# A change to a kernel

A Trainium2 kernel in raw Bass for eight cores. Each change is traced through the code before it is run; then its result is given, and at the end why.

## The inputs

The reference program's inputs, by name, type and shape, before any split over the cores:

~~~text
x: float32 [8, 512, 256]
ctx_1024: float32 [8, 1024, 256]
mask_BxSxS2_if1: int32 [8, 512, 1024]
L0_xattn_w_q: float32 [256, 256]
L0_xattn_b_q: float32 [256]
L0_xattn_w_k: float32 [256, 256]
L0_xattn_b_k: float32 [256]
L0_xattn_w_v: float32 [256, 256]
L0_xattn_b_v: float32 [256]
L0_xattn_w_o: float32 [256, 256]
L0_xattn_b_o: float32 [256]
L0_ffn_w_gate: float32 [704, 256]
L0_ffn_w_up: float32 [704, 256]
L0_ffn_w_down: float32 [256, 704]
~~~

## The kernel

This version passes the check below. Parts that the changes do not touch are left out, as marked.

~~~python
import numpy as np
def build(nc, io):
    from concourse import mybir
    from contextlib import ExitStack
    f32, bf16, i32 = mybir.dt.float32, mybir.dt.bfloat16, mybir.dt.int32
    ALU, ACT, AX = mybir.AluOpType, mybir.ActivationFunctionType, mybir.AxisListType
    P = 128
    D = io["b_v"].shape[1]
    TT = io["x"].shape[0] * io["x"].shape[2] // D
    S = TT * P
    S2 = io["mask"].shape[2] // 2
    H, DK = 16, 16
    KT = S2 // P
    DC = D // P
    HM = P // DK
    MT = H // HM
    PAR = 2
    GH = P // 32
    HALVES = 2
    QUARTERS = 4
    TH = TT // HALVES
    SH = S // HALVES
    G = HALVES * MT
    SETS = G * KT
    RING = 6
    NPROB = 3
    BLK = 16
    I = io["w_gate_up"].shape[2] // DC
    IK = io["w_down"].shape[1] // D
    IP = IK * P
    FINE = ((0, 256), (256, 256), (512, I - 512))
    WIDE = ((0, 3 * P), (3 * P, I - 3 * P))
    EPS = 1e-5
    NEG = -1e9
    ROOM = 40.0
    SCALE = DK ** -0.5
    MAGIC = 1.5 * 2.0 ** 22
    UNIT = 1.5 * 2.0 ** 22
    QSTEPS = 9
    UNTIE = 1.0 - 2.0 ** -22
    WPIECE = 704
    NWP = DC * 2 * I // WPIECE
    DPIECE = IK * D // 2
    WARM = 6
    BANKM = 7
    EARLY = {17: [("op", 0)], 18: [("op", 1)], 22: [("tq", 0)], 23: [("tq", 1)], 25: [("gu", 0, 0)], 27: [("gu", 0, 1)], 29: [("gu", 0, 2)]}
    FLAG_AT = 24
    LOOKS = {3: 0, 4: 1, 5: 2, 6: 3}
    SQUARES = {1: 0, 2: 1}
    AHEAD = {2: 2, 3: 3}
    def pieces(again, t):
        return FINE if again or t == 0 else WIDE
    TAIL = [(("gu", 1, 0), (4, 5)), (("op", 2), (AHEAD[2],)), (("op", 3), (AHEAD[3],)), (("gu", 1, 1), (0, 1)),
            (("th", 0, 0), (7,)), (("th", 0, 1), (6,)), (("th", 0, 2), (7,)), (("dn", 0), (6,)), (("tq", 2), (2,)), (("tq", 3), (3,)),
            (("gu", 2, 0), (4, 5)), (("gu", 2, 1), (0, 1)), (("gu", 3, 0), (2, 3)), (("th", 1, 0), (7,)), (("th", 1, 1), (6,)),
            (("dn", 1), (4,)), (("gu", 3, 1), (6, 7)), (("th", 2, 0), (5,)), (("th", 2, 1), (0,)), (("dn", 2), (1,)),
            (("th", 3, 0), (2,)), (("th", 3, 1), (3,)), (("dn", 3), (4,))]
    BY_ACT = [("gu", 1, 0), ("less", 2), ("op", 2), ("less", 3), ("op", 3), ("gu", 1, 1), ("th", 0, 0), ("th", 0, 1), ("th", 0, 2),
              ("absx", 2), ("absx", 3), ("dn", 0), ("tq", 2), ("tq", 3), ("abs", 1, 0, 2), ("gu", 2, 0), ("gu", 2, 1),
              ("gu", 3, 0), ("th", 1, 0), ("th", 1, 1), ("abs", 2, 0, 2), ("abs", 3, 0, 1), ("dn", 1), ("gu", 3, 1), ("th", 2, 0), ("th", 2, 1),
              ("abs", 3, 1, 2), ("dn", 2), ("th", 3, 0), ("th", 3, 1), ("dn", 3)]
    BY_POOL = [(0, 0), (0, 1), (0, 2), (1, 0), (1, 1), (2, 0), (2, 1), (3, 0)]
    BY_DVE = [(3, 1)]
    ADDED = [0, 1, 2]
    ABS = [st[1:] for st in BY_ACT if st[0] == "abs"]
    FIRST = [st for t in sorted(EARLY) for st in EARLY[t]]
    REDO = [st for t in range(TT) for st in [("op", t), ("tq", t)] + [("gu", t, ch) for ch in range(len(FINE))] + [("th", t, 0), ("th", t, 1), ("dn", t)]]
    F_STEPS = [(0,) + st for st in FIRST] + [(0,) + st for st, _ in TAIL] + [(1,) + st for st in REDO]
    FI = {st: k for k, st in enumerate(F_STEPS)}
    F_BANKS = [(BANKM,)] * len(FIRST) + [b for _, b in TAIL] + [(k % 8,) for k in range(len(REDO))]
    EARLIER = [[max((j for j in range(k) if b in F_BANKS[j]), default=None) for b in F_BANKS[k]] for k in range(len(F_STEPS))]
    GUS = [st for st in F_STEPS if st[1] == "gu"]
    WIDES = [st for st in GUS if len(F_BANKS[FI[st]]) == 2]
    DONE = len(FIRST) + len(TAIL)
    LAST = (0, "dn", 3)
    def chunks_in(st):
        if st[0]:
            return ((0, 1), (2,))[st[3]]
        return (st[3],)
    def blocks_in(st):
        if st[0]:
            return ((0, 1, 2, 3), (4, 5))[st[3]]
        if st[2] == 0:
            return (2 * st[3], 2 * st[3] + 1)
        return ((0, 1, 2), (3, 4, 5))[st[3]]
    with ExitStack() as ctx:
        def sb(name, shape, dt=f32):
            return ctx.enter_context(nc.sbuf_tensor(name, shape, dt))
        def pb(name, shape, dt=f32):
            return ctx.enter_context(nc.psum_tensor(name, shape, dt))
        def sem(name):
            return ctx.enter_context(nc.semaphore(name))
# ... lines 93 to 111 left out
        bsh = sb("bsh", [P, HALVES, MT, 2])
        v_aug = sb("v_aug", [P, KT, H, DK + 1])
        prob = sb("prob", [P, NPROB, GH, 512])
        oT, oden, oc = sb("oT", [P, 512]), sb("oden", [P, 16]), sb("oc", [P, SH])
        on = sb("on", [P, MT, S])
# ... lines 117 to 119 left out
        g_max, g_den = sb("g_max", [P, 2]), sb("g_den", [P, 2])
        g_v = mask_in[:, 0:2, :].rearrange("p t s -> p (t s)").bitcast(f32).rearrange("p (k e) -> p k e", k=KT)
        x2, xq = sb("x2", [P, TT, D]), sb("xq", [P, TT, D])
        y = xn
# ... lines 124 to 132 left out
        score = pb("score", [P, RING, 512])
        o_ps, bankM = pb("o_ps", [P, 512]), pb("bankM", [P, 512])
        def f_bank_of(k, n=0):
            u = F_BANKS[k][n]
            return score[:, u, :] if u < RING else (o_ps, bankM)[u - RING][:]
        x_loaded = [sem(f"x_loaded{u}") for u in range(HALVES)]
        ctx_loaded = [sem(f"ctx_loaded{u}") for u in range(3)]
# ... lines 140 to 147 left out
        xt_filled, xt_kept = sem("xt_filled"), sem("xt_kept")
        k_filled, k_kept, k_squared = sem("k_filled"), sem("k_kept"), sem("k_squared")
        q_filled, q_squared, q1_squared, qz_ready = (sem(n) for n in ("q_filled", "q_squared", "q1_squared", "qz_ready"))
        k1_filled, k1_kept, k1_squared, xt1_kept = sem("k1_filled"), sem("k1_kept"), sem("k1_squared"), sem("xt1_kept")
        n_filled, n_taken, diag_ready, b_filled, b_ready = (sem(n) for n in ("n_filled", "n_taken", "diag_ready", "b_filled", "b_ready"))
        v_filled, v_taken = sem("v_filled"), sem("v_taken")
        qk_done, exp_done, pv_done, o_free, o_norm = (sem(n) for n in ("qk_done", "exp_done", "pv_done", "o_free", "o_norm"))
        wgu_ready, wd_ready, w_rounded, w_scaled = (sem(n) for n in ("wgu_ready", "wd_ready", "w_rounded", "w_scaled"))
        mask_seen, flagcol_ready, fl_filled, flag_ready = (sem(n) for n in ("mask_seen", "flagcol_ready", "fl_filled", "flag_ready"))
# ... lines 157 to 166 left out
        def f_freed(eng, k):
            gu = F_STEPS[k][1] == "gu"
            eng.wait_ge(f_taken if gu else f_copied, sum((st[1] == "gu") == gu for st in F_STEPS[:k + 1]))
        def piece(k):
            if k < NWP:
                n, lo, raw, dst = WPIECE, k * WPIECE, wgu_raw, wguT[:].rearrange("p c n -> p (c n)")
                b = lo // BLK
            else:
                n, lo, raw, dst = DPIECE, (k - NWP) * DPIECE, wd_raw, wdT[:].rearrange("p k n -> p (k n)")
                b = (NWP * WPIECE + lo) // BLK
            return b, n // BLK, raw[:, lo:lo + n], dst[:, lo:lo + n]
        def blocks_of(ap):
            return ap.rearrange("p (k e) -> p k e", e=BLK)
        def each(ap):
            return ap.unsqueeze(2).to_broadcast([P, ap.shape[1], BLK])
        def v_bank(kt):
            if kt < 2:
                return score[:, 4 + kt, 0:D]
            return bankM[:, D * (kt % 2):D * (kt % 2 + 1)]
        def stand(eng):
            eng.sem_inc(passed, 1)
        def alone(eng, s, value):
            eng.wait_ge(s, value)
            stand(eng)
        def flag_of(eng):
            alone(eng, flag_ready, 1)
            return eng.value_load(flag_word[0:1, 0:1], min_val=0, max_val=1)
        @block.sync
        def _(sp):
            def load(dst, src, s):
                sp.dma_start(dst, src).then_inc(s, 16)
# ... lines 198 to 206 left out
            def load_gate_up(u):
                cols = slice(DC * I * u, DC * I * (u + 1))
                load(wgu_raw[:, cols], io["w_gate_up"][u], wgu_loaded[u])
# ... lines 210 to 217 left out
            for t in range(TT):
                if t in ADDED:
                    sp.wait_ge(y_added, t + 1)
                else:
                    f_freed(sp, FI[(0, "dn", t)])
                sp.dma_start(out[:, t, :], y[:, t, :]).then_inc(y_stored, 16)
# ... lines 224 to 226 left out
            with sp.If(flag > 0):
                alone(sp, pv_done, SETS)
                for t in range(TT):
                    alone(sp, g_kept, H * t + 1)
# ... lines 231 to 253 left out
            def inv_std(var, out, added, ready, n):
                nc.gpsimd.tensor_scalar(out, var, EPS, None, ALU.add).then_inc(added, 1)
                pool.wait_ge(added, n + 1)
                nc.gpsimd.tensor_tensor(out, out, neghalf[:].to_broadcast([P, out.shape[1]]), ALU.pow).then_inc(ready, 1)
            def scale_weight(k):
                b, nb, raw, _ = piece(k)
                pool.wait_ge(w_rounded, k + 1)
                nc.gpsimd.tensor_tensor(blocks_of(raw), blocks_of(raw), each(wsc[:, b:b + nb]), ALU.mult).then_inc(w_scaled, 1)
# ... lines 262 to 273 left out
            def factors(u):
                ts = slice(TH * u, TH * u + TH)
                pool.wait_ge(mv2_ready, TH * u + TH)
                inv_std(mv2[:, ts, 1], rstd2[:, ts], eps2_added, rstd2_ready, u)
                pool.wait_ge(rstd2_ready, u + 1)
                nc.gpsimd.tensor_tensor(rscale[:, ts, :], rfac[:].unsqueeze(1).to_broadcast([P, TH, 2]),
                                        rstd2[:, ts].unsqueeze(2).to_broadcast([P, TH, 2]), ALU.mult).then_inc(rscale_ready, 1)
            def scaled_back(n):
                t, ch = BY_POOL[n]
                lo, width = pieces(0, t)[ch]
                hi = lo + width
                v, sc = hid[:, t, lo:hi], qsc[:, t, (D + lo) // BLK:(D + hi) // BLK]
                pool.wait_ge(h_rounded, n + 1)
                nc.gpsimd.tensor_tensor(blocks_of(v), blocks_of(v), each(sc), ALU.mult).then_inc(hq_made, 1)
# ... lines 288 to 292 left out
            def add_residual(t):
                f_freed(pool, FI[(0, "dn", t)])
                nc.gpsimd.tensor_tensor(y[:, t, :], y[:, t, :], x2[:, t, :], ALU.add).then_inc(y_added, 1)
# ... lines 296 to 309 left out
        def _(act):
            act.wait_ge(ones_ready, 1)
            nc.scalar.activation(primed[:], ones[:], ACT.Exp)
            def keep_k1(n, lo, src):
                act.wait_ge(k1_filled, n)
                nc.scalar.activation(kT[:, 1, lo:lo + 256], src, ACT.Identity, bias=bk[:, 1:2]).then_inc(k1_kept, 1)
            def square_k(m, lo, n, ready):
                nc.scalar.activation(ksq[:, m, lo:lo + n], kT[:, m, lo:lo + n], ACT.Square).then_inc(ready, 1)
            def look(t):
                act.wait_ge(mask_loaded[t // 2], 16)
                nc.scalar.activation(mask_in[:, t, :].bitcast(f32), mask_in[:, t, :], ACT.Relu, scale=-1.0, bias=1.0,
                                     accum_out=zeros[:, t:t + 1]).then_inc(mask_seen, 1)
            def less_mean(t):
                act.wait_ge(neg_made, t - TH + 1)
                bank = f_bank_of(FI[(0, "op", t)])
                nc.scalar.activation(xq[:, t, :], bank[:, 0:D], ACT.Identity, bias=negmean[:, t:t + 1]).then_inc(xc_ready, 1)
            def evac(st):
# ... lines 327 to 329 left out
                if wide:
                    act.wait_ge(gate_filled, WIDES.index(st) + 1)
                else:
                    act.wait_ge(f_filled, k + 1)
                if kind == "op":
                    if st[0] == 0:
                        act.wait_ge(neg_made, t - TH + 1)
                    nc.scalar.copy(x2[:, t, :], bank[:, 0:D]).then_inc(f_copied, 1)
                elif kind == "dn":
                    nc.scalar.copy(y[:, t, :], bank[:, 0:D]).then_inc(f_copied, 1)
                elif kind == "tq":
                    nc.scalar.copy(xqT[:, t], bank[:, 0:D].rearrange("p (c s) -> p c s", c=DC)).then_inc(f_copied, 1)
                elif kind == "gu":
                    o, n = pieces(st[0], t)[st[3]]
                    if wide:
                        ins = nc.scalar.activation(hid[:, t, o:o + n], bank[:, 0:n], ACT.Silu)
                    else:
                        ins = nc.scalar.activation(hid[:, t, o:o + n], bank[:, 0:n], ACT.Tanh, scale=0.5)
                    ins.then_inc(f_tanh, 1)
                else:
                    js = blocks_in(st)
                    nc.scalar.copy(hqT[:, t, js[0]:js[-1] + 1, :].rearrange("p k t -> p (k t)"), bank[:, 0:P * len(js)]).then_inc(f_copied, 1)
            def magnitude(t, first, end):
                act.wait_ge(h_scaled, ABS.index((t, first, end)) + 1)
                lo, hi = WIDE[first][0], sum(WIDE[end - 1])
                nc.scalar.activation(fm[:, t % 2, lo:hi], hid[:, t, lo:hi], ACT.Abs, scale=2.0 ** 22).then_inc(h_abs, 1)
            def magnitude_x(t):
                act.wait_ge(x_scaled, t - TH + 1)
                nc.scalar.activation(fx[:, t - TH, :], xq[:, t, :], ACT.Abs, scale=2.0 ** 22).then_inc(x_abs, 1)
            act.wait_ge(k_kept, 1)
            square_k(0, 0, 256, k_squared)
            keep_k1(1, 0, score[:, 1, 0:256])
            act.wait_ge(k_kept, 2)
            square_k(0, 256, 256, k_squared)
            keep_k1(2, 256, score[:, 3, 0:256])
            act.wait_ge(k_kept, 3)
            square_k(0, 512, 256, k_squared)
            act.wait_ge(k_kept, 4)
            square_k(0, 768, 256, k_squared)
            act.wait_ge(xt_filled, 1)
            nc.scalar.copy(xT[:, 0].rearrange("p c s -> p (c s)"), bankM[:]).then_inc(xt_kept, 1)
            keep_k1(3, 512, score[:, 1, 0:256])
            act.wait_ge(q_filled, 1)
# ... lines 373 to 375 left out
            keep_k1(4, 768, score[:, 3, 0:256])
            for s in range(2 * SETS):
                t, p = divmod(s, 2)
                g, kt = divmod(t, KT)
                hf, m = divmod(g, MT)
                act.wait_ge(qk_done, s + 1)
                if s % (2 * KT) == 0:
                    act.wait_ge(b_ready, min(g + 1, 3))
                if t >= NPROB:
                    act.wait_ge(pv_done, t - NPROB + 1)
                u = 2 * (s % (RING // 2))
                nc.scalar.activation(prob[:, t % NPROB, 2 * p:2 * p + 2, :], score[:, u:u + 2, :], ACT.Exp, scale=SCALE,
                                     bias=bsh[:, hf, m, p:p + 1]).then_inc(exp_done, 1)
                if p == 1:
                    for st in EARLY.get(t, []):
# ... lines 391 to 394 left out
                    if t in SQUARES:
                        act.wait_ge(k1_kept, 2 + 2 * SQUARES[t])
                        square_k(1, 512 * SQUARES[t], 512, k1_squared)
            for st in BY_ACT:
                if st[0] == "abs":
                    magnitude(*st[1:])
                elif st[0] == "absx":
                    magnitude_x(st[1])
                elif st[0] == "less":
                    less_mean(st[1])
                else:
                    evac((0,) + st)
            flag = flag_of(act)
# ... lines 408 to 418 left out
        def _(dve):
            count = [0]
            rounded_to = [0] * (NWP + 2)
            def link(ins):
                count[0] += 1
                ins.then_inc(dve_chain, 1)
                dve.wait_ge(dve_chain, count[0])
# ... lines 426 to 443 left out
            def rounded(tiles, ready, lag=0):
                done = [0] * len(tiles)
                for step in range(QSTEPS + lag * (len(tiles) - 1)):
                    for i, (v, sc, rs, m, pre) in enumerate(tiles):
                        k = step - lag * i
                        if 0 <= k < QSTEPS:
# ... lines 450 to 452 left out
                            if k == QSTEPS - 1:
                                ins.then_inc(ready, 1)
                            else:
                                count[0] += 1
                                done[i] = count[0]
                                ins.then_inc(dve_chain, 1)
            def weight(ks, first, end):
                for step in range(first, end):
                    for k in ks:
                        b, nb, raw, dst = piece(k)
                        if step == 0:
                            dve.wait_ge(wgu_loaded[k // 2] if k < NWP else wd_loaded, 16)
                        elif step == QSTEPS - 1:
                            dve.wait_ge(w_scaled, k + 1)
                        else:
                            dve.wait_ge(dve_chain, rounded_to[k])
                        if step == QSTEPS - 1:
                            nc.vector.transpose(dst, raw).then_inc(wgu_ready if k < NWP else wd_ready, 1)
                            continue
                        ins = round_stage(step, raw, wsc[:, b:b + nb], wrs[:, b:b + nb], qm[:, k % 2, 0:raw.shape[1]], (1.0 / 6.0, UNTIE))
                        if step == QSTEPS - 2:
                            ins.then_inc(w_rounded, 1)
                        else:
                            count[0] += 1
                            rounded_to[k] = count[0]
                            ins.then_inc(dve_chain, 1)
            def moments(u):
                dve.wait_ge(x_loaded[u], 16)
                for t in (2 * u, 2 * u + 1):
                    ins = nc.vector.bn_stats(stat[:, t, :], xres[:, t, :])
                link(ins)
                for t in (2 * u, 2 * u + 1):
                    ins = nc.vector.bn_aggr(mv[:, t, :], stat[:, t, :])
                ins.then_inc(mv_ready, 1)
            def scaled(u):
                dve.wait_ge(mv_ready, u + 1)
                dve.wait_ge(rstd_ready, u + 1)
                for t in (2 * u, 2 * u + 1):
                    nc.vector.tensor_scalar(xn[:, t, :], xres[:, t, :], mv[:, t, 0:1], rstd[:, t:t + 1],
                                            ALU.subtract, ALU.mult).then_inc(xn_ready, 1)
            def keep_k(n, lo, src):
                dve.wait_ge(k_filled, n)
                nc.vector.tensor_scalar(kT[:, 0, lo:lo + src.shape[1]], src, bk[:, 0:1], None, ALU.add).then_inc(k_kept, 1)
            def masked(hf, m, bank):
                dve.wait_ge(q_filled, hf + 1)
                src = bank.unsqueeze(1).to_broadcast([P, PAR, SH])
                nc.vector.scalar_tensor_tensor(qz[:, m, hf], src, bq[:, m:m + 1], pm[:].unsqueeze(2).to_broadcast([P, PAR, SH]),
                                               ALU.add, ALU.mult).then_inc(qz_ready, 1)
            def square_q1(m):
                dve.wait_ge(qz_ready, 2 + m + 1)
                link(nc.vector.tensor_tensor(qsq[:, 1, m, :], qz[:, m, 1, 0, :], qz[:, m, 1, 1, :], ALU.add))
                nc.vector.tensor_tensor(qsq[:, 1, m, :], qsq[:, 1, m, :], qsq[:, 1, m, :], ALU.mult).then_inc(q1_squared, 1)
            def peak_k(n, m, half, bank):
                dve.wait_ge(n_filled, n)
                nc.vector.tensor_reduce(pk[:, m, half:half + 1], bank[0:HM, :], AX.X, ALU.max).then_inc(n_taken, 1)
            def peak_q(n, hf, bank):
                dve.wait_ge(n_filled, n)
                nc.vector.tensor_reduce(pq[:, hf, :], bank[0:HM, :].rearrange("p (m q) -> p m q", m=MT), AX.X, ALU.max).then_inc(n_taken, 1)
            def spread(hf, ms, n):
                dve.wait_ge(n_taken, n)
                for m in ms:
                    link(nc.vector.scalar_tensor_tensor(bound[:, hf, m:m + 1], pk[:, m, 0:1], pk[:, m, 1:2], pq[:, hf, m:m + 1],
                                                        ALU.max, ALU.add))
                for m in ms:
                    ins = nc.vector.tensor_scalar(diag[:, hf, m, :], ident[0:HM, 0:HM], bound[:, hf, m:m + 1], -0.5 * SCALE,
                                                  ALU.mult, ALU.mult)
                ins.then_inc(diag_ready, 1)
            def shifts(n, hf, ms, bank):
                dve.wait_ge(b_filled, n)
                src = bank[:, 0:HM * len(ms)].rearrange("p (e h) -> p e h", h=4)
                nc.vector.tensor_reduce(bsh[:, hf, ms[0]:ms[-1] + 1, :].rearrange("p m e -> p (m e)"), src, AX.X, ALU.min).then_inc(b_ready, 1)
            def keep_v(kt):
                if kt == 0:
                    dve.wait_ge(bv_loaded, 16)
                    dve.wait_ge(vones_ready, 1)
                dve.wait_ge(v_filled, kt + 1)
                bank = v_bank(kt)
                nc.vector.tensor_tensor(v_aug[:, kt, :, 0:DK], bank.rearrange("p (h e) -> p h e", e=DK),
                                        bv[:].rearrange("p (h e) -> p h e", e=DK), ALU.add).then_inc(v_taken, 1)
            def flag_inputs():
                dve.wait_ge(mask_seen, TT)
                link(nc.vector.tensor_reduce(flags[:, 0:1], zeros[:], AX.X, ALU.max))
                dve.wait_ge(b_ready, 3)
                link(nc.vector.tensor_reduce(flags[:, 1:2], bsh[:].rearrange("p f m e -> p (f m e)"), AX.X, ALU.min))
                link(nc.vector.tensor_scalar(flags[:, 2:3], flags[:, 0:1], 0.0, None, ALU.is_le))
                link(nc.vector.tensor_scalar(flags[:, 3:4], flags[:, 1:2], -ROOM, None, ALU.is_ge))
                link(nc.vector.tensor_tensor(flagcol[:], flags[:, 2:3], flags[:, 3:4], ALU.mult))
                nc.vector.tensor_scalar(flagcol[:], flagcol[:], -1.0, 1.0, ALU.mult, ALU.add).then_inc(flagcol_ready, 1)
            def flag_out():
                dve.wait_ge(fl_filled, 1)
                link(nc.vector.tensor_scalar(flag_word[:, 0:1], bankM[0:1, 0:1], 0.5, None, ALU.is_gt))
                nc.vector.tensor_copy(flag_word[:, 1:2], flag_word[:, 0:1]).then_inc(flag_ready, 1)
            def o_step(g):
                hf, m = divmod(g, MT)
                dve.wait_ge(pv_done, KT * (g + 1))
                link(nc.vector.transpose(oT[:], o_ps[:]))
                dve.sem_inc(o_free, 1)
                t1 = oT[:].rearrange("p (c r) -> p c r", r=32)
                link(nc.vector.reciprocal(oden[:].unsqueeze(2), t1[:, :, DK:DK + 1]))
                link(nc.vector.tensor_tensor(oc[:].rearrange("p (c a d) -> p a c d", a=PAR, d=DK),
                                             oT[:].rearrange("p (a c r) -> p a c r", a=PAR, r=32)[:, :, :, 0:DK],
                                             oden[:].rearrange("p (a c) -> p a c", a=PAR).unsqueeze(3).to_broadcast([P, PAR, SH // 32, DK]),
                                             ALU.mult))
                nc.vector.transpose(on[:, m, SH * hf:SH * (hf + 1)], oc[:]).then_inc(o_norm, 1)
            def project(t, again=0):
                k = FI[(again, "op", t)]
                if again:
                    f_freed(dve, k)
                else:
                    dve.wait_ge(xres_ready, t + 1)
                    dve.wait_ge(f_filled, k + 1)
# ... lines 564 to 569 left out
            def project_late(t):
                k = FI[(0, "op", t)]
                dve.wait_ge(f_filled, k + 1)
                link(nc.vector.bn_stats(stat2[:, t, :], f_bank_of(k)[:, 0:D]))
                nc.vector.bn_aggr(mv2[:, t, :], stat2[:, t, :]).then_inc(mv2_ready, 1)
                dve.wait_ge(mv2_ready, t + 1)
                nc.vector.tensor_scalar(negmean[:, t:t + 1], mv2[:, t, 0:1], -1.0, None, ALU.mult).then_inc(neg_made, 1)
            def inputs_again(t):
                nb = D // BLK
                rounded([(xq[:, t, :], qsc[:, t, 0:nb], qrs[:, t, 0:nb], xm[:, t % 2, :], (rscale[:, t, 0:1], rscale[:, t, 1:2]))], xq_ready)
# ... lines 580 to 610 left out
            def hidden(t, ch, again=0):
                st = (again, "gu", t, ch)
                k = FI[st]
                o, n = pieces(again, t)[ch]
                hg, bank = hid[:, t, o:o + n], f_bank_of(k)
                dve.wait_ge(f_tanh, GUS.index(st) + 1)
                if len(F_BANKS[k]) == 2:
                    dve.wait_ge(f_filled, k + 1)
                    nc.vector.tensor_tensor(hg, hg, f_bank_of(k, 1)[:, 0:n], ALU.mult).then_inc(f_taken, 1)
                else:
                    link(nc.vector.scalar_tensor_tensor(hg, hg, 1.0, bank[:, 0:n], ALU.add, ALU.mult))
                    nc.vector.scalar_tensor_tensor(hg, hg, 0.5, bank[:, n:2 * n], ALU.mult, ALU.mult).then_inc(f_taken, 1)
            def hidden_again(t):
                b0 = D // BLK
                tiles = []
                for ch, (lo, n) in enumerate(FINE):
                    f_freed(dve, FI[(1, "gu", t, ch)])
                    hi = lo + n
                    bs = slice(b0 + lo // BLK, b0 + hi // BLK)
                    tiles.append((hid[:, t, lo:hi], qsc[:, t, bs], qrs[:, t, bs], qm[:, t % 2, lo:hi], (1.0 / 6.0, UNTIE)))
                rounded(tiles, hq_ready)
            def of_chunks(t, first, end):
                lo = pieces(0, t)[first][0]
                hi = sum(pieces(0, t)[end - 1])
                bs = slice((D + lo) // BLK, (D + hi) // BLK)
                return hid[:, t, lo:hi], qsc[:, t, bs], qrs[:, t, bs], fm[:, t % 2, lo:hi]
            def front(t, first, end):
                v, sc, rs, m = of_chunks(t, first, end)
                f_freed(dve, FI[(0, "gu", t, end - 1)])
                for k in range(3):
                    link(round_stage(k, v, sc, rs, m, (1.0 / 6.0, UNTIE)))
                ins = round_stage(3, v, sc, rs, m, (1.0 / 6.0, UNTIE))
                if (t, first, end) in ABS:
                    ins.then_inc(h_scaled, 1)
                else:
                    link(ins)
            def back(t, first, end):
                v, sc, rs, m = of_chunks(t, first, end)
                if (t, first, end) in ABS:
                    dve.wait_ge(h_abs, ABS.index((t, first, end)) + 1)
                    link(nc.vector.scalar_tensor_tensor(v, m, UNIT, v, ALU.max, ALU.subtract))
                    for ch in range(first, end):
                        v, sc, rs, m = of_chunks(t, ch, ch + 1)
                        ins = nc.vector.scalar_tensor_tensor(v, m, UNIT, v, ALU.max, ALU.subtract)
                        if (t, ch) in BY_POOL:
                            ins.then_inc(h_rounded, 1)
                else:
                    for k in range(4, 7):
                        link(round_stage(k, v, sc, rs, xm[:, 0, 0:v.shape[1]], None))
# ... lines 660 to 663 left out
            def general():
                done = [0]
                def chain(ins):
                    done[0] += 1
                    ins.then_inc(dve_g, 1)
                    alone(dve, dve_g, done[0])
                alone(dve, f_copied, sum(st[1] != "gu" for st in F_STEPS[:DONE]))
                chain(nc.vector.tensor_copy(g_v.rearrange("p k (h e) -> p k h e", e=DK), v_aug[:, :, :, 0:DK]))
                for t in range(TT):
# ... lines 673 to 676 left out
                    for h in range(H):
# ... lines 678 to 693 left out
                        if par == 0:
                            ins = nc.vector.tensor_scalar(on[rows, m, cols], score[rows, 2, 0:P], pm[rows, 0:1], None, ALU.mult)
                        else:
                            ins = nc.vector.scalar_tensor_tensor(on[rows, m, cols], score[rows, 2, 0:P], pm[rows, 1:2], on[rows, m, cols],
                                                                 ALU.mult, ALU.add)
# ... lines 699 to 714 left out
                    for ch in range(len(FINE)):
                        hidden(t, ch, 1)
                    hidden_again(t)
            nc.vector.memset(warm[:], 0.0).then_inc(warm_ready, 1)
            nc.vector.memset(ones[:], 1.0).then_inc(ones_ready, 1)
            nc.vector.memset(ones8[:], 1.0).then_inc(ones_ready, 1)
            dve.sem_inc(g_kept, 1)
            dve.wait_ge(head_ready, 1)
            link(nc.vector.tensor_reduce(pm[:], headsum[:].rearrange("p (a b) -> p b a", b=PAR), AX.X, ALU.add))
            keep_k(1, 0, score[:, 0, 0:256])
            keep_k(2, 256, score[:, 2, 0:256])
            moments(0)
            keep_v(0)
            scaled(0)
            keep_v(1)
            keep_k(3, 512, score[:, 0, 0:256])
            keep_k(4, 768, score[:, 2, 0:256])
            peak_k(1, 0, 0, o_ps)
            peak_k(2, 0, 1, score[:, 0, :])
            masked(0, 0, score[:, 4, 0:SH])
            dve.wait_ge(q_squared, 1)
            masked(0, 1, score[:, 5, 0:SH])
            peak_q(3, 0, o_ps)
            spread(0, (0,), 3)
            shifts(1, 0, (0,), o_ps)
            moments(1)
            weight((0,), 0, 1)
            scaled(1)
            keep_v(2)
            weight((1,), 0, 1)
            weight((0, 1), 1, 3)
            keep_v(3)
            weight((0, 1), 3, 4)
            keep_v(4)
            peak_k(4, 1, 0, bankM)
            weight((0,), 4, 5)
            keep_v(5)
            peak_k(5, 1, 1, bankM)
            spread(0, (1,), 5)
            weight((1,), 4, 5)
            keep_v(6)
            shifts(2, 0, (1,), bankM)
            weight((0, 1), 5, 6)
            keep_v(7)
            weight((0, 1), 6, 8)
            dve.wait_ge(xt_filled, 2)
            nc.vector.tensor_copy(xT[:, 1].rearrange("p c s -> p (c s)"), bankM[:]).then_inc(xt1_kept, 1)
            weight((2,), 0, 1)
            o_step(0)
            weight((3,), 0, 1)
            weight((2, 3), 1, 4)
            weight((0, 1), 8, 9)
            weight((2, 3), 4, 5)
            masked(1, 0, bankM[:, 0:SH])
            masked(1, 1, bankM[:, SH:2 * SH])
            square_q1(0)
            square_q1(1)
            weight((2, 3), 5, 6)
            peak_q(6, 1, bankM)
            spread(1, (0, 1), 6)
            weight((2, 3), 6, 7)
            shifts(3, 1, (0, 1), bankM)
            weight((2, 3), 7, 8)
            weight((4, 5), 0, 2)
            o_step(1)
            weight((4, 5), 2, 3)
            project(0)
            project(1)
            weight((2, 3), 8, 9)
            inputs(0, False)
            flag_inputs()
            weight((4, 5), 3, 6)
            o_step(2)
            flag_out()
            weight((4, 5), 6, 8)
            hidden(0, 0)
            front(0, 0, 1)
            back(0, 0, 1)
            weight((4, 5), 8, 9)
            hidden(0, 1)
            front(0, 1, 2)
            back(0, 1, 2)
            hidden(0, 2)
            front(0, 2, 3)
            back(0, 2, 3)
            o_step(3)
# ... lines 801 to 807 left out
            back(1, 0, 2)
            hidden(2, 1)
            front(2, 0, 2)
            hidden(3, 0)
            front(3, 0, 1)
            back(2, 0, 2)
            back(3, 0, 1)
            hidden(3, 1)
            front(3, 1, 2)
            back(3, 1, 2)
            flag = flag_of(dve)
            with dve.If(flag > 0):
                general()
        @block.tensor
        def _(pe):
            def mm(out, lhsT, rhs, start=True, stop=True):
                return nc.tensor.matmul(out, lhsT, rhs, start=start, stop=stop)
            def project_k(bank, m, quarter):
                for c in range(DC):
                    ins = mm(bank, wk_in[:, m, c * P:(c + 1) * P], cT[:, quarter, c, :], c == 0, c == DC - 1)
                return ins
            def turn_x(bank, hf):
                for c in range(DC):
                    for t in range(TH):
                        pe.wait_ge(xn_ready, TH * hf + t + 1)
                        ins = nc.tensor.transpose(bank[:, SH * c + P * t:SH * c + P * (t + 1)], xn[:, TH * hf + t, c * P:(c + 1) * P], ident[:])
                ins.then_inc(xt_filled, 1)
            def project_q(banks, hf):
                for m in range(MT):
                    for c in range(DC):
                        ins = mm(banks[m], wq_in[:, m, c * P:(c + 1) * P], xT[:, hf, c, :], c == 0, c == DC - 1)
                ins.then_inc(q_filled, 1)
            def project_v(kt):
                for c in range(DC):
                    ins = mm(v_bank(kt), cT[:, kt // 2, c, kt % 2 * P:(kt % 2 + 1) * P], wvT[:, c, :], c == 0, c == DC - 1)
                ins.then_inc(v_filled, 1)
            def norms(bank, squares):
                mm(bank[0:HM, :], headsum[:], squares).then_inc(n_filled, 1)
            def bounds(n, hf, ms, bank):
                pe.wait_ge(diag_ready, n)
                mm(bank[:, 0:HM * len(ms)], ones8[:], diag[:, hf, ms[0]:ms[-1] + 1, :].rearrange("p m h -> p (m h)")).then_inc(b_filled, 1)
            def qk(t):
                g, kt = divmod(t, KT)
                hf, m = divmod(g, MT)
                if t == 0:
                    pe.wait_ge(n_taken, 2)
                    pe.wait_ge(k1_kept, 3)
                elif t == 1:
                    pe.wait_ge(q_squared, MT)
                    pe.wait_ge(qz_ready, 2)
                else:
                    pe.wait_ge(exp_done, 2 * t - 2)
                if kt == 0:
                    pe.wait_ge(qz_ready, g + 1)
                for j in range(GH):
                    if j == 2:
                        if t == 0:
                            pe.wait_ge(k_kept, 4)
                            pe.wait_ge(k1_kept, 4)
                        else:
                            pe.wait_ge(exp_done, 2 * t - 1)
                    rows = slice(32 * j, 32 * j + 32)
                    ins = mm(score[:, (GH * t + j) % RING, :], kT[rows, m, kt * P:(kt + 1) * P],
                             qz[rows, m, hf].rearrange("p a q -> p (a q)"))
                    if j % 2:
                        ins.then_inc(qk_done, 1)
            def pv(t):
                g, kt = divmod(t, KT)
                hf, m = divmod(g, MT)
                if g == 0:
                    pe.wait_ge(v_taken, kt + 1)
                elif kt == 0:
                    pe.wait_ge(o_free, g)
                pe.wait_ge(exp_done, 2 * t + 2)
                for par in range(PAR):
                    for j in range(GH):
                        ins = mm(o_ps[32 * j:32 * j + DK + 1, SH * par:SH * (par + 1)], v_aug[:, kt, HM * m + PAR * j + par, :],
                                 prob[:, t % NPROB, j, SH * par:SH * (par + 1)], kt == 0 and par == 0, kt == KT - 1 and par == PAR - 1)
                ins.then_inc(pv_done, 1)
            def f_step(st):
                k, again, kind, t = FI[st], st[0], st[1], st[2]
                bank = f_bank_of(k)
                for earlier, b in zip(EARLIER[k], F_BANKS[k]):
                    if not again and kind == "op" and t in AHEAD:
                        continue
                    if earlier is not None:
                        f_freed(pe, earlier)
                    elif b == BANKM:
                        pe.wait_ge(b_ready, 3)
                    elif b == RING:
                        pe.wait_ge(o_free, G)
                if k == FI[(0, "gu", 0, 0)]:
                    pe.wait_ge(flag_ready, 1)
                if kind == "op":
                    ahead, summed = not again and t in AHEAD, not again and t < TH
                    if again:
                        mm(bank[:, 0:D], ident[:], xres[:, t, :], True, False)
                    pe.wait_ge(wo_loaded, 16)
                    pe.wait_ge(o_norm, G + 1 if again else MT * (t // TH + 1))
                    for j in range(DC - 1 if ahead else 0, DC):
                        ins = mm(bank[:, 0:D], on[:, j, t * P:(t + 1) * P], woT[:, j, :], summed and j == 0, j == DC - 1)
                elif kind == "tq":
                    pe.wait_ge(xq_ready, t + 1 + again * TT)
                    for j in range(DC):
                        ins = nc.tensor.transpose(bank[:, j * P:(j + 1) * P], xq[:, t, j * P:(j + 1) * P], ident[:])
                elif kind == "gu":
                    o, n = pieces(again, t)[st[3]]
                    pe.wait_ge(wgu_ready, NWP)
                    f_freed(pe, FI[(again, "tq", t)])
                    wide = len(F_BANKS[k]) == 2
                    out = (bank[:, 0:n], f_bank_of(k, 1)[:, 0:n]) if wide else (bank[:, 0:n], bank[:, n:2 * n])
                    for half in range(2):
                        for j in range(DC):
                            ins = mm(out[half], xqT[:, t, j, :], wguT[:, j, I * half + o:I * half + o + n],
                                     j == 0 and (wide or half == 0), j == DC - 1 and (wide or half == 1))
                        if wide and half == 0:
                            ins.then_inc(gate_filled, 1)
                elif kind == "th":
                    pe.wait_ge(pad_ready, 1)
                    for ch in chunks_in(st):
                        if again:
                            pe.wait_ge(hq_ready, len(BY_DVE) + len(FINE) * t + ch + 1)
                        elif (t, ch) in BY_POOL:
                            pe.wait_ge(hq_made, BY_POOL.index((t, ch)) + 1)
                        else:
                            pe.wait_ge(hq_ready, BY_DVE.index((t, ch)) + 1)
                    for i, j in enumerate(blocks_in(st)):
                        ins = nc.tensor.transpose(bank[:, i * P:(i + 1) * P], hid[:, t, j * P:(j + 1) * P], ident[:])
                else:
                    for th in [x for x in F_STEPS if x[:3] == (again, "th", t)]:
                        if st == LAST and th[3] == 0:
                            continue
                        ins = down(st, th)
                ins.then_inc(f_filled, 1)
            def op_ahead(t):
                bank = score[:, AHEAD[t], :]
                pe.wait_ge(exp_done, 2 * SETS - 2)
                pe.wait_ge(xres_ready, t + 1)
                mm(bank[:, 0:D], ident[:], xres[:, t, :], True, False)
                pe.wait_ge(wo_loaded, 16)
                pe.wait_ge(o_norm, G - 1)
                mm(bank[:, 0:D], on[:, 0, t * P:(t + 1) * P], woT[:, 0, :], False, False)
            def down(st, th):
                k, t = FI[st], st[2]
                bank, added = f_bank_of(k), not st[0] and t in ADDED
                if th[3] == 0:
                    f_freed(pe, EARLIER[k][0])
                    if not added:
                        f_freed(pe, FI[(st[0], "op", t)])
                        mm(bank[:, 0:D], ident[:], x2[:, t, :], True, False)
                    pe.wait_ge(wd_ready, 2)
                f_freed(pe, FI[th])
                for j in blocks_in(th):
                    ins = mm(bank[:, 0:D], hqT[:, t, j, :], wdT[:, j, :], added and j == 0, j == IK - 1)
                return ins
            def keep_warm(n):
                for _ in range(n):
                    mm(score[:, 5, :], warm[:, 0:P], warm[:])
            def general():
                alone(pe, f_copied, sum(st[1] != "gu" for st in F_STEPS[:DONE]))
                alone(pe, f_taken, sum(st[1] == "gu" for st in F_STEPS[:DONE]))
                for t in range(TT):
                    for h in range(H):
                        r, m, j, par = t * H + h, h // HM, h % HM // PAR, h % PAR
                        rows = slice(32 * j, 32 * j + 32)
                        alone(pe, g_kept, r + 1)
                        for u in range(2):
                            ins = mm(score[:, u, :], qz[rows, m, t // TH, par, t % TH * P:(t % TH + 1) * P], kT[rows, m, u * 512:(u + 1) * 512])
                        ins.then_inc(g_score, 1)
                        alone(pe, g_scaled, r + 1)
                        for k in range(KT):
                            ins = nc.tensor.transpose(score[:, k // 4, (k % 4) * P:(k % 4 + 1) * P], g_prob[:, k * P:(k + 1) * P], ident[:])
                        ins.then_inc(g_turned, 1)
                        alone(pe, g_copied, r + 1)
                        for k in range(KT):
                            ins = mm(score[rows, 2, 0:P], g_v[:, k, P * m + 32 * j:P * m + 32 * j + 32],
                                     g_probT[:, k * P:(k + 1) * P], k == 0, k == KT - 1)
                        ins.then_inc(g_out, 1)
                alone(pe, g_kept, H * TT + 1)
                for st in REDO:
                    f_step((1,) + st)
            def side(t, slot):
                if slot == 0:
                    if t == 0:
                        bounds(1, 0, (0,), o_ps)
                    elif t < KT - 1:
                        pe.wait_ge(v_taken, t + 1)
                        if t in (4, 5):
                            pe.wait_ge(n_taken, t)
                        if t == 6:
                            pe.wait_ge(b_ready, 2)
                        project_v(t + 1)
                    elif t == FLAG_AT:
                        f_freed(pe, FI[(0, "tq", 1)])
                        pe.wait_ge(flagcol_ready, 1)
                        mm(bankM[0:1, 0:1], flagcol[:], ones[:]).then_inc(fl_filled, 1)
                elif t in (3, 4):
                    pe.wait_ge(v_taken, t + 2)
                    pe.wait_ge(k1_squared, t - 2)
                    norms(bankM, ksq[:, 1, 512 * (t - 3):512 * (t - 2)])
                elif t == 5:
                    pe.wait_ge(v_taken, 7)
                    bounds(2, 0, (1,), bankM)
                elif t == 7:
                    pe.wait_ge(v_taken, KT)
                    turn_x(bankM, 1)
                elif t == 10:
                    pe.wait_ge(xt1_kept, 1)
                    project_q((bankM[:, 0:SH], bankM[:, SH:2 * SH]), 1)
                elif t == 12:
                    pe.wait_ge(qz_ready, 4)
                    pe.wait_ge(q1_squared, MT)
                    norms(bankM, qsq[:, 1].rearrange("p m q -> p (m q)"))
                elif t == 13:
                    pe.wait_ge(n_taken, 6)
                    bounds(3, 1, (0, 1), bankM)
                elif t == SETS - 1:
                    op_ahead(2)
                for st in EARLY.get(t, []):
                    if slot == 1:
                        f_step((0,) + st)
            pe.wait_ge(warm_ready, 1)
            for _ in range(WARM):
                mm(o_ps[:], warm[:, 0:P], warm[:])
            pe.wait_ge(ctx_loaded[0], 16)
            pe.wait_ge(wk_loaded, 16)
            project_k(score[:, 0, 0:256], 0, 0).then_inc(k_filled, 1)
            project_k(score[:, 1, 0:256], 1, 0).then_inc(k1_filled, 1)
            pe.wait_ge(ctx_loaded[1], 16)
            project_k(score[:, 2, 0:256], 0, 1).then_inc(k_filled, 1)
            project_k(score[:, 3, 0:256], 1, 1).then_inc(k1_filled, 1)
            pe.wait_ge(wv_loaded, 16)
            project_v(0)
            project_v(1)
            pe.wait_ge(ctx_loaded[2], 16)
            pe.wait_ge(k_kept, 1)
            project_k(score[:, 0, 0:256], 0, 2).then_inc(k_filled, 1)
            pe.wait_ge(k_kept, 2)
            project_k(score[:, 2, 0:256], 0, 3).then_inc(k_filled, 1)
            pe.wait_ge(head_ready, 1)
            pe.wait_ge(k_squared, 2)
            norms(o_ps, ksq[:, 0, 0:512])
            pe.wait_ge(id_ready, 1)
            turn_x(bankM, 0)
            pe.wait_ge(k1_kept, 1)
            project_k(score[:, 1, 0:256], 1, 2).then_inc(k1_filled, 1)
            pe.wait_ge(k_kept, 3)
            pe.wait_ge(k_squared, 4)
            norms(score[:, 0, :], ksq[:, 0, 512:S2])
            pe.wait_ge(v_taken, 2)
            pe.wait_ge(wq_loaded, 16)
            pe.wait_ge(xt_kept, 1)
            project_q((score[:, 4, 0:SH], score[:, 5, 0:SH]), 0)
            pe.wait_ge(k1_kept, 2)
            project_k(score[:, 3, 0:256], 1, 3).then_inc(k1_filled, 1)
            pe.wait_ge(n_taken, 1)
            pe.wait_ge(q_squared, MT)
            norms(o_ps, qsq[:, 0].rearrange("p m q -> p (m q)"))
            pe.wait_ge(ones_ready, 2)
            for t in range(SETS + 1):
                if t < SETS:
                    qk(t)
                    side(t, 0)
                if t >= 1:
                    pv(t - 1)
                if t == SETS:
                    op_ahead(3)
                if t < SETS:
                    side(t, 1)
            for st, _ in TAIL[:-2]:
                f_step((0,) + st)
            f_freed(pe, FI[(0, "gu", 3, 0)])
            down(LAST, (0, "th", 3, 0))
            keep_warm(2)
            f_step((0, "th", 3, 1))
            f_step(LAST)
            flag = flag_of(pe)
            with pe.If(flag > 0):
                general()
def blocks(w):
    n, k = w.shape
    return np.ascontiguousarray(w.reshape(n // 32, 32, k // 128, 4, 32).transpose(3, 1, 2, 0, 4)).reshape(128, -1)
def chunked(w):
    k, n = w.shape
    return np.ascontiguousarray(w.reshape(k // 128, 128, n).transpose(1, 0, 2))
def halves(rows):
    return np.ascontiguousarray(rows.reshape(128, 2, -1).transpose(1, 0, 2))
def laid_out(i):
    gate, up, down = (np.asarray(i["L0_ffn_w_" + n]) for n in ("gate", "up", "down"))
    gate_up = np.concatenate([gate, up])
    filled = np.zeros((down.shape[0], -(-down.shape[1] // 128) * 128), down.dtype)
    filled[:, :down.shape[1]] = down
    shared = {"w_gate_up": halves(blocks(gate_up)), "w_down": blocks(filled)}
    for n in "vo":
        shared[f"w_{n}"] = chunked(np.asarray(i[f"L0_xattn_w_{n}"]).T)
        b = np.asarray(i[f"L0_xattn_b_{n}"])
        shared[f"b_{n}"] = np.ascontiguousarray(np.broadcast_to(b, (128, b.shape[0])))
    for n in "qk":
        w = np.asarray(i[f"L0_xattn_w_{n}"])
        turned = chunked(w.T).reshape(128, w.shape[1] // 128, -1, 128).transpose(0, 2, 1, 3)
        shared[f"w_{n}"] = np.ascontiguousarray(turned.reshape(128, -1))
    biases = [np.asarray(i[f"L0_xattn_b_{n}"]).reshape(-1, 128).T for n in "kq"]
    room = np.zeros((128, 64 - sum(b.shape[1] for b in biases)), biases[0].dtype)
    shared["w_k"] = np.ascontiguousarray(np.concatenate([shared["w_k"], *biases, room], axis=1))
    per_core = []
    for c in range(i["x"].shape[0]):
        ctx = chunked(np.asarray(i["ctx_1024"][c]).T)
        quarters = ctx.reshape(128, ctx.shape[1], 4, -1).transpose(2, 0, 1, 3).reshape(4, 128, -1)
        per_core.append(dict(
            shared, x=halves(chunked(np.asarray(i["x"][c]))),
# ... lines 1118 to 1120 left out
def kernel(**inputs):
    import concourse.bacc as bacc
    from concourse import mybir
    from concourse.bass_utils import run_bass_kernel_spmd as run
    per_core = laid_out(inputs)
    nc = bacc.Bacc("TRN2", target_bir_lowering=False, num_devices=1)
    io = {name: nc.dram_tensor(name, a.shape, mybir.dt.from_np(a.dtype), kind="ExternalInput").ap()
          for name, a in per_core[0].items()}
    io["out"] = nc.dram_tensor("out", np.asarray(inputs["x"]).shape[1:], mybir.dt.float32, kind="ExternalOutput").ap()
    build(nc, io)
    r = run(nc, per_core, core_ids=list(range(len(per_core))))
    return np.stack([r.results[c]["out"] for c in range(len(per_core))])
~~~

## The check

Each version is built for the chip and then run in the instruction-level simulator with its race detector on. The run must end, and the outputs must be finite and agree with the reference within bounds. A version can fail by a data race, a semaphore race, a deadlock, NaN or inf, wrong values, a read of memory that it has not written, or a refusal by the build. The simulator fills memory that was never written with NaN and refuses most reads of bytes that still belong to an earlier tile.

## Change 1, to the kernel above

~~~diff
--- before.py
+++ after.py
@@ -43,8 +43,9 @@
     DPIECE = IK * D // 2
     WARM = 6
     BANKM = 7
+    BATCH = 3
     EARLY = {17: [("op", 0)], 18: [("op", 1)], 22: [("tq", 0)], 23: [("tq", 1)], 25: [("gu", 0, 0)], 27: [("gu", 0, 1)], 29: [("gu", 0, 2)]}
-    FLAG_AT = 24
+    FLAG_AT = 25
     LOOKS = {3: 0, 4: 1, 5: 2, 6: 3}
     SQUARES = {1: 0, 2: 1}
     AHEAD = {2: 2, 3: 3}
@@ -753,9 +754,9 @@
             spread(0, (1,), 5)
             weight((1,), 4, 5)
             keep_v(6)
-            shifts(2, 0, (1,), bankM)
             weight((0, 1), 5, 6)
             keep_v(7)
+            shifts(2, 0, (1,), bankM)
             weight((0, 1), 6, 8)
             dve.wait_ge(xt_filled, 2)
             nc.vector.tensor_copy(xT[:, 1].rearrange("p c s -> p (c s)"), bankM[:]).then_inc(xt1_kept, 1)
@@ -846,31 +847,28 @@
             def bounds(n, hf, ms, bank):
                 pe.wait_ge(diag_ready, n)
                 mm(bank[:, 0:HM * len(ms)], ones8[:], diag[:, hf, ms[0]:ms[-1] + 1, :].rearrange("p m h -> p (m h)")).then_inc(b_filled, 1)
-            def qk(t):
+            def qk(s):
+                t, p = divmod(s, 2)
                 g, kt = divmod(t, KT)
                 hf, m = divmod(g, MT)
-                if t == 0:
+                if s == 0:
                     pe.wait_ge(n_taken, 2)
                     pe.wait_ge(k1_kept, 3)
-                elif t == 1:
+                elif s == 1:
+                    pe.wait_ge(k_kept, 4)
+                    pe.wait_ge(k1_kept, 4)
+                elif s == 2:
                     pe.wait_ge(q_squared, MT)
                     pe.wait_ge(qz_ready, 2)
                 else:
-                    pe.wait_ge(exp_done, 2 * t - 2)
-                if kt == 0:
+                    pe.wait_ge(exp_done, s - 2)
+                if kt == 0 and p == 0:
                     pe.wait_ge(qz_ready, g + 1)
-                for j in range(GH):
-                    if j == 2:
-                        if t == 0:
-                            pe.wait_ge(k_kept, 4)
-                            pe.wait_ge(k1_kept, 4)
-                        else:
-                            pe.wait_ge(exp_done, 2 * t - 1)
+                for j in (2 * p, 2 * p + 1):
                     rows = slice(32 * j, 32 * j + 32)
                     ins = mm(score[:, (GH * t + j) % RING, :], kT[rows, m, kt * P:(kt + 1) * P],
                              qz[rows, m, hf].rearrange("p a q -> p (a q)"))
-                    if j % 2:
-                        ins.then_inc(qk_done, 1)
+                ins.then_inc(qk_done, 1)
             def pv(t):
                 g, kt = divmod(t, KT)
                 hf, m = divmod(g, MT)
@@ -994,8 +992,6 @@
                         pe.wait_ge(v_taken, t + 1)
                         if t in (4, 5):
                             pe.wait_ge(n_taken, t)
-                        if t == 6:
-                            pe.wait_ge(b_ready, 2)
                         project_v(t + 1)
                     elif t == FLAG_AT:
                         f_freed(pe, FI[(0, "tq", 1)])
@@ -1005,11 +1001,11 @@
                     pe.wait_ge(v_taken, t + 2)
                     pe.wait_ge(k1_squared, t - 2)
                     norms(bankM, ksq[:, 1, 512 * (t - 3):512 * (t - 2)])
-                elif t == 5:
-                    pe.wait_ge(v_taken, 7)
+                elif t == 6:
+                    pe.wait_ge(v_taken, KT)
                     bounds(2, 0, (1,), bankM)
                 elif t == 7:
-                    pe.wait_ge(v_taken, KT)
+                    pe.wait_ge(b_ready, 2)
                     turn_x(bankM, 1)
                 elif t == 10:
                     pe.wait_ge(xt1_kept, 1)
@@ -1064,16 +1060,33 @@
             pe.wait_ge(q_squared, MT)
             norms(o_ps, qsq[:, 0].rearrange("p m q -> p (m q)"))
             pe.wait_ge(ones_ready, 2)
-            for t in range(SETS + 1):
-                if t < SETS:
-                    qk(t)
-                    side(t, 0)
-                if t >= 1:
-                    pv(t - 1)
-                if t == SETS:
-                    op_ahead(3)
-                if t < SETS:
-                    side(t, 1)
+            qk(0)
+            qk(1)
+            side(0, 0)
+            qk(2)
+            side(0, 1)
+            for s in range(3, 2 * SETS, BATCH):
+                last = min(s + BATCH, 2 * SETS)
+                for r in range(s, last):
+                    qk(r)
+                a = (last - 1) // 2
+                if last == 2 * SETS:
+                    side(a, 0)
+                    pv(a - 1)
+                    side(a, 1)
+                elif last % 2 == 0:
+                    side(a - 1, 0)
+                    pv(a - 2)
+                    side(a - 1, 1)
+                    side(a, 0)
+                else:
+                    side(a - 1, 0)
+                    pv(a - 3)
+                    side(a - 2, 1)
+                    pv(a - 2)
+                    side(a - 1, 1)
+            pv(SETS - 1)
+            op_ahead(3)
             for st, _ in TAIL[:-2]:
                 f_step((0,) + st)
             f_freed(pe, FI[(0, "gu", 3, 0)])
~~~

### Trace

1. The hunks in order.
 - `BATCH = 3` is a new constant. `FLAG_AT` goes from 24 to 25, which moves the flag matmul into `bankM`.
 - On the vector queue, `shifts(2, 0, (1,), bankM)` moves after `keep_v(7)`. It reads bankM, waits on b_filled and increments b_ready.
 - `qk` now takes a half-step s and writes two `score` banks, with waits on n_taken, k_kept, k1_kept, q_squared, qz_ready and exp_done.
 - `side` at t = 6, slot 0 loses its `b_ready` wait.
 - `bounds(2)` moves from t = 5 to t = 6, slot 1, with `v_taken >= KT`. `turn_x(bankM, 1)` now waits `b_ready >= 2`.
 - The main tensor loop is rebuilt in batches of three half-steps, which reorders `qk`, `pv` and `side`.

2. Sizes. Four 256-column pieces fill kT, so S2 = 1024 and KT = 8. MT = 2, G = 4, SETS = 32, so s runs 0..63. Half-step s writes banks 2s % 6 and the next one: 0/1, 2/3, 4/5, repeating. ACT reads `u = 2 * (s % (RING // 2))`, the same pair.

3. Does the loop issue every step exactly once?
 - Before the loop: qk 0, 1, side(0,0), qk 2, side(0,1).
 - s=3 (last 6, a=2): side(1,0), pv0, side(1,1), side(2,0).
 - s=6 (last 9, a=4): side(3,0), pv1, side(2,1), pv2, side(3,1).
 - s=9 (a=5): side(4,0), pv3, side(4,1), side(5,0).
 - s=12 (a=7): side(6,0), pv4, side(5,1), pv5, side(6,1).
 - s=60 (last 63, a=31): side(30,0), pv28, side(29,1), pv29, side(30,1).
 - s=63 (last 64): side(31,0), pv30, side(31,1). Then pv31 and `op_ahead(3)`.
 
 All 32 pv and 64 side calls occur, in order within each slot.

4. Are the score banks free when written?
 - s=0 (banks 0/1) waits `n_taken >= 2` and `k1_kept >= 3`.
 - s=1 (banks 2/3) waits `k_kept >= 4` and `k1_kept >= 4`, covering both `keep_k(4)` on bank 2 and `keep_k1(4)` on bank 3.
 - s=2 (banks 4/5) waits `q_squared` and `qz_ready >= 2`.
 - From s=3, `exp_done >= s - 2` means exp s-3, the previous reader of that pair, has finished.
 
 Within a batch the three pairs are distinct, and j = 2p and 2p+1 go to two different banks, so two row tiles never share one. `qk_done` rises once per s, on the second matmul. The Trainium skill's TensorE page says matmuls complete in program order, so that increment covers both.

5. Can running qk ahead of pv starve ACT? exp s needs `pv_done >= t - 2` for t >= 3. The batch starting at s ends with qk(s+2), which needs exps 0..s-1.
 - s=9: exp 8 (t=4) needs pv1; pv2 has been issued.
 - s=12: exp 11 (t=5) needs pv2; pv3 has been issued.
 - s=15: exp 14 (t=7) needs pv4; pv5 has been issued.
 - s=33: exp 32 (t=16) needs pv13 and b_ready 3; pv14 has been issued and `bounds(3)` was at s=27.
 
 The pattern repeats every two batches. Each pv(t) needs 2t+2 exps, never more than qk and pv already issued provide. This closes.

6. ACT may also stop in `EARLY` after exp 2t+1 until side(t,1). Lines 391-394 are left out, so the strictest reading is used: a block at each entry.
 - t=17: batch s=36 has qk38, needing 36 exps (0..35), all before the stop. pv16 follows, then side(17,1).
 - t=18: same batch. pv17 needs 36 exps, then side(18,1).
 - t=22: batch s=45 needs 45 exps, below 46.
 - t=23: batch s=48, qk50 needs 48 exps (0..47), exactly those before the stop; then pv22 and side(23,1).
 - t=25: batch s=51 needs 51, below 52.
 - t=27: batch s=54 needs 54, below 56. The next batch's qk59 needs 57, after side(27,1) has issued.
 - t=29: batch s=60, qk62 needs 60 (0..59), exactly met; pv28 needs 58; then side(29,1).
 
 Two of these meet their bound with nothing to spare, but they do meet it.

7. Flag matmul. Does side(25,0) come after the step it waits on? It waits `f_freed(pe, FI[(0, "tq", 1)])`. tq 1 is issued by side(23,1) in batch s=48, and side(25,0) is in batch s=51. At 24 it would have sat in front of side(23,1), so the constant matches the new order. side(25,0) precedes pv24 and side(25,1). pv24 waits o_free 3, from `o_step(2)`, which waits only pv_done 24 (pv23 issued) after `flag_inputs`. `flag_out` then gives flag_ready, which gu(0,0) in side(25,1) awaits. No cycle.

8. bankM in the first phase.
 - project_v(2), (3), (4) wait v_taken 2, 3, 4, so the vector engine is off the bank before each write.
 - side(3,1) norms waits v_taken 5; project_v(5) waits n_taken 4; side(4,1) norms waits v_taken 6; project_v(6) waits n_taken 5; project_v(7) waits v_taken 7.
 - `bounds(2)` at side(6,1) waits `v_taken >= 8`, so `keep_v(7)` has read its half. `turn_x` waits b_ready 2, so `shifts(2)` has read.
 
 The removed b_ready wait before project_v(7) protected the old earlier bounds write, which now comes later. Since side(7,1) follows side(6,1) on the queue, its dropped v_taken wait is already met.

9. Does the vector order match? keep_v(6) → weight → keep_v(7) → shifts(2) → weight → copy of xt 2. The tensor engine gives project_v(6), project_v(7), bounds(2), turn_x in that order. diag_ready 2 comes from `spread(0, (1,), 5)`, earlier on the vector queue. Leaving `shifts` in front of keep_v(7) would have closed a cycle with `v_taken >= KT`; the move removes it. `shifts` does not touch `dve_chain`, so counts hold. exp 16 needs b_ready 2; bounds(2) was issued in batch s=12, and qk17 in batch s=15 needs only 15 exps.

10. k1_squared 1 and 2 come after exps 3 and 5, whose qk are issued before side(3,1) and side(4,1), with no pv required. pv0 writes o_ps after exp_done 2, which implies b_ready 1, so `shifts(1)` has read o_ps. pv8 (batch s=18) waits o_free 1: `o_step(0)` sits behind xt_filled 2, from side(7,1) in batch s=15. pv7 precedes pv8.

11. Later uses. project_q (side(10,1)) waits xt1_kept, norms (12,1) waits qz_ready 4, bounds (13,1) waits n_taken 6; qk32 needs qz_ready 3, reachable since q_filled 2 is issued in batch s=21. op 0 follows pv16, whose o_free 2 comes from `o_step(1)`. `op_ahead(2)` writes bank 2, last read by exp 61, and waits `exp_done >= 62`. `op_ahead(3)` follows it on bank 3, read by the same exp. On qk63 the banks are 0/1, no overlap.

12. Weighing. No new engine operand or buffer appears, and no fault was met. The riskiest new access is `bounds(2)` into bankM beside `keep_v(7)`, closed by `pe.wait_ge(v_taken, KT)`. The tightest liveness points are t = 23 and t = 29, where qk50 and qk62 need exactly the exps that precede ACT's stop. The forecast is a pass; the left-out ACT and Pool lines are the remaining doubt.

Verdict before the run: it passes the check (chance of passing: 93 in 100).

### Result

The version passed the check. It also gave the right result on a Trainium2 chip.

## Why change 1 passed

A near version deadlocked:

~~~text
DeadlockException: Deadlock detected!
simulate(): machine quiescent with 27 timeline(s) still parked — deadlock:
  core 0 I-144: parked on SemWait { wait: SyncWait { sync_type: semaphore, id: 157, ant_name: Some("w_rounded"), wait_mode: sem_ge_imm, wait_value: Some(1), wait_reg: None }, receive_overhead_ns: 35 }
  core 0 I-274: parked on SemWait { wait: SyncWait { sync_type: semaphore, id: 152, ant_name: Some("pv_done"), wait_mode: sem_ge_imm, wait_value: Some(5), wait_reg: None }, receive_overhead_ns: 8 }
[cut]
~~~

From that version to this one:

~~~diff
--- before.py
+++ after.py
@@ -46,5 +46,5 @@
     BATCH = 3
     EARLY = {17: [("op", 0)], 18: [("op", 1)], 22: [("tq", 0)], 23: [("tq", 1)], 25: [("gu", 0, 0)], 27: [("gu", 0, 1)], 29: [("gu", 0, 2)]}
-    FLAG_AT = 24
+    FLAG_AT = 25
     LOOKS = {3: 0, 4: 1, 5: 2, 6: 3}
     SQUARES = {1: 0, 2: 1}
@@ -755,7 +755,7 @@
             weight((1,), 4, 5)
             keep_v(6)
-            shifts(2, 0, (1,), bankM)
             weight((0, 1), 5, 6)
             keep_v(7)
+            shifts(2, 0, (1,), bankM)
             weight((0, 1), 6, 8)
             dve.wait_ge(xt_filled, 2)
@@ -993,6 +993,4 @@
                         if t in (4, 5):
                             pe.wait_ge(n_taken, t)
-                        if t == 6:
-                            pe.wait_ge(b_ready, 2)
                         project_v(t + 1)
                     elif t == FLAG_AT:
@@ -1004,9 +1002,9 @@
                     pe.wait_ge(k1_squared, t - 2)
                     norms(bankM, ksq[:, 1, 512 * (t - 3):512 * (t - 2)])
-                elif t == 5:
-                    pe.wait_ge(v_taken, 7)
+                elif t == 6:
+                    pe.wait_ge(v_taken, KT)
                     bounds(2, 0, (1,), bankM)
                 elif t == 7:
-                    pe.wait_ge(v_taken, KT)
+                    pe.wait_ge(b_ready, 2)
                     turn_x(bankM, 1)
                 elif t == 10:
~~~

The riskiest point is `bankM` under the new tensor order. Batch s = 12 (`last` 15, a = 7) issues `side(6, 0)`, pv(4), `side(5, 1)`, pv(5), `side(6, 1)`.

The near version waited `b_ready >= 2` at `side(6, 0)`, while `bounds(2, ...)`, whose `b_filled` feeds the `shifts(2, ...)` that raises `b_ready`, stood in `side(5, 1)`, later on the same queue. The tensor queue waited on its own later matmul. The rule, from the code, is that a queue's wait must be fed by something not behind it.

The message fits. pv(3) was the last issued, so `pv_done` stops at 4, and the wait for 5 is likely exp 14 on ACT (t = 7). The wait for `w_rounded` 1 is likely Pool's first `scale_weight`: its increment sits in `weight((0, 1), 6, 8)`, behind `shifts(2, ...)`.

Now the wait is gone from t = 6, `bounds(2, ...)` is in `side(6, 1)` behind `pe.wait_ge(v_taken, KT)`, `shifts` follows `keep_v(7)`, and `turn_x` waits `b_ready` 2. The earlier kernel was safe because its loop issued `side(5, 1)` before `side(6, 0)`.

`FLAG_AT = 24` would have stalled later too: batch s = 48 issues `side(24, 0)` before `side(23, 1)`, which holds tq 1 (not run).

The trace in hindsight. The forecast was right. Steps 8 and 9 decided it: the order `project_v(7)`, `bounds(2)`, `turn_x`, with `shifts` behind `keep_v(7)`. Step 7 also saw why 24 no longer works for `FLAG_AT`.

Step 6 is false in "Two of these meet their bound with nothing to spare": there are three. At t = 17, qk38 needs exps 0..35, exactly those before ACT's stop, as at t = 23 and t = 29. Step 12 repeats it by naming only "t = 23 and t = 29".

Step 6 also rested on the left-out lines inside the `EARLY` loop, read strictly. The passing run settles, for the simulator, that neither these nor the left-out Pool lines block; the reported chip run also gave the right result.

To carry over. When a loop on one queue is re-batched so that later slots issue before earlier ones, list the new issue order and check that no wait stands in front of the instruction, on that same queue, which feeds it through another engine.
